# A change to a kernel

A Trainium2 kernel in raw Bass. Each change is traced through the code before it is run; then its result is given, and at the end why.

## The inputs

From the reference program:

~~~python
kernel_name = 'mk_conv_seq_d2_conv_nchw1024_r4_e644af'
~~~

The reference program's inputs, by name, type and shape:

~~~text
x: float32 [4, 256, 16, 16]
L0_conv_w1: float32 [64, 256, 1, 1]
L0_conv_gn1_scale: float32 [64]
L0_conv_gn1_bias: float32 [64]
L0_conv_w_off: float32 [27, 64, 3, 3]
L0_conv_b_off: float32 [27]
L0_conv_w2: float32 [64, 64, 3, 3]
L0_conv_gn2_scale: float32 [64]
L0_conv_gn2_bias: float32 [64]
L0_conv_w3: float32 [256, 64, 1, 1]
L0_conv_gn3_scale: float32 [256]
L0_conv_gn3_bias: float32 [256]
L1_conv_w1: float32 [64, 256, 1, 1]
L1_conv_peg_w: float32 [64, 1, 3, 3]
L1_conv_peg_b: float32 [64]
L1_conv_w2: float32 [64, 64, 3, 3]
L1_conv_w3: float32 [256, 64, 1, 1]
L1_conv_bn1_g: float32 [64]
L1_conv_bn1_b: float32 [64]
L1_conv_bn1_m: float32 [64]
L1_conv_bn1_v: float32 [64]
L1_conv_bn2_g: float32 [64]
L1_conv_bn2_b: float32 [64]
L1_conv_bn2_m: float32 [64]
L1_conv_bn2_v: float32 [64]
L1_conv_bn3_g: float32 [256]
L1_conv_bn3_b: float32 [256]
L1_conv_bn3_m: float32 [256]
L1_conv_bn3_v: float32 [256]
~~~

## The kernel

This version passes the check below. Parts that the changes do not touch are left out, as marked.

~~~python
from contextlib import ExitStack
import concourse.bass as bass
from concourse import mybir
P = 128
B, C, H, W = 4, 256, 16, 16
HALVES = 2
B2 = B // HALVES
N = H * W
CB = 64
TAPS = 9
OFF = 3 * TAPS
OFF_ROWS = 32
CH = C // P
PIX = B2 * N
NQ = N // P
T = B2 * NQ
ROWS_Q = H // NQ
PER_SLOT = 3
SLOT_OF = (1, 2, 0)
TURNS = TAPS // PER_SLOT
TAPS_A = 5
BANK = 512
V_MAIN = BANK // CB
UNITS = T * HALVES
ROOT_AT, NORMALISE_AT = 20, 22
WHOLE = UNITS - HALVES
THIRDS = tuple((i, j) for i in range(WHOLE) for j in range(TURNS)) + tuple(
    (WHOLE + h, j) for j in range(TURNS) for h in range(HALVES))
def third_after(t, k):
    return THIRDS.index((HALVES * t + 1, k // PER_SLOT)) + 1
def products_before(i, j):
    return i + 1 if i < WHOLE else WHOLE + HALVES * j + i - WHOLE + 1
HP, WP = H + 2, W + 2
EPS = 1e-5
QMAX = float(2 ** 15 - 1)
LEAST_MAX = 1e-12
ROUND = 1.5 * 2.0 ** 23
SQRT2 = 1.4142135623730951
LEAST_POWER = 2.0 ** -14
# ... lines 40 to 44 left out
ALU = mybir.AluOpType
ACT = mybir.ActivationFunctionType
AX_X = mybir.AxisListType.X
(V_GN1S, V_GN1B, V_GN2S, V_GN2B, V_GN3S, V_GN3B, V_PEGB, V_BOFF, V_BNG, V_BNB, V_BNM, V_BNV) = (
    0, 1, 2, 3, 4, 8, 12, 13, 14, 18, 22, 26)
V_COLS = 30
Q_W1, Q_PEG, Q_W2, Q_W3 = 0, CH * CB, CH * CB + TAPS, CH * CB + TAPS + TAPS * CB
Q_COLS = Q_W3 + C
C_FOLD, C_COORD, C_ID, C_AVG8, C_DEV8 = 0, CB, CB + H, CB + H + P, CB + H + 2 * P
C_COLS = C_DEV8 + P
PIECES = ((0, 0, 0, 2), (0, 1, 0, 2), (1, 0, 0, 2), (1, 1, 0, 2))
IDLE = (7, 2, 3, 4, 8, 5, 1, 7, 7, 5, 0, 6, 0, 6, 0, 2, 0, 3)
def build(nc, x, first, pairs, consts, woff, grid, w2, w3, wq, out):
    with ExitStack() as ctx:
        def sb(name, shape, dt=F32):
            return ctx.enter_context(nc.sbuf_tensor(name, shape, dt))
        def ps(name, shape):
            return ctx.enter_context(nc.psum_tensor(name, shape, F32))
        def sem(name):
            return ctx.enter_context(nc.semaphore(name))
# ... lines 65 to 78 left out
        w2_sb = sb("w2_sb", [P, TAPS * CB])
# ... lines 80 to 85 left out
        feat = sb("feat", [P, B2, HP, WP])
        feat_flat = sb("feat_flat", [P, PIX])
        om_sb = sb("om_sb", [P, PIX])
        omt_sb = sb("omt_sb", [P, B2, NQ, HALVES, OFF_ROWS])
# ... lines 90 to 93 left out
        v_sb = sb("v_sb", [P, B, NQ, TAPS, CB])
        feat2 = sb("feat2", [P, B2, N])
        spent = [g_cols[0][h][:].rearrange("p k n -> p (k n)") for h in range(HALVES)]
        SIZE = CH * PIX * HALVES
        def pieces(t):
            return t.rearrange("p (c b h n) -> p c b h n", c=CH, b=B2, h=HALVES)
# ... lines 100 to 133 left out
        slot = [ps(f"slot{i}", [P, 2 * BANK]) for i in range(3)]
        acc = [ps(f"acc{b2}", [P, BANK]) for b2 in range(B2)]
        small = [slot[2][:, BANK * b2:BANK * b2 + BANK] for b2 in range(B2)]
        first_in, pairs_in, consts_in, woff_in, grid_in, w2_in, w3_in, wq_in, stored = (
            sem(n) for n in ("first_in", "pairs_in", "consts_in", "woff_in", "grid_in", "w2_in", "w3_in", "wq_in", "stored"))
# ... lines 139 to 150 left out
        gn_ready = sem("gn_ready")
        feat_ready = sem("feat_ready")
        flat_ready = sem("flat_ready")
# ... lines 154 to 156 left out
        omt_done = sem("omt_done")
        omt_ready = sem("omt_ready")
        mask_ready = sem("mask_ready")
        diff_ready = sem("diff_ready")
# ... lines 161 to 164 left out
        v_done = sem("v_done")
        v_ready = sem("v_ready")
        g_ready = sem("g_ready")
        turned = sem("turned")
        g_copied = sem("g_copied")
        sampled = sem("sampled")
# ... lines 171 to 190 left out
        block = ctx.enter_context(nc.Block())
        def window(tile, b2, k):
            dy, dx = k // 3, k % 3
            return tile[:, b2, dy:dy + H, dx:dx + W]
        def inner(tile, b2):
            return tile[:, b2, 1:1 + H, 1:1 + W]
        def image(t):
            return t.rearrange("p (y x) -> p y x", y=H)
        def conv3_out(c, h, b2):
            if b2 == 1 and c == 0:
                return acc[h][:, 0:N]
            bank = c * (1 - b2)
            return slot[h][:, BANK * bank:BANK * bank + N]
        def vars_of(b2):
            return acc[0][:, 0:4] if b2 == 0 else slot[1][:, BANK:BANK + 4]
        def sums_of(n, b2):
            return acc[0][:, N:N + 8] if n == 3 else small[b2][:, 0:8]
        spread = [small[0][:, P + P * b2:2 * P + P * b2] for b2 in range(B2)]
        def rows(h):
            return slice(CB * h, CB * h + CB)
        def flat(t):
            return t.rearrange("p h n -> p (h n)")
# ... lines 213 to 215 left out
        def _(sp):
# ... lines 217 to 222 left out
            sp.dma_start(grid_sb[:], grid).then_inc(grid_in, 16)
            sp.dma_start(consts_sb[:], consts).then_inc(consts_in, 16)
            sp.dma_start(w2_sb[:], w2).then_inc(w2_in, 16)
            sp.dma_start(wq_sb[:], wq).then_inc(wq_in, 16)
            sp.dma_start(w3_sb[:], w3).then_inc(w3_in, 16)
# ... lines 228 to 234 left out
        def _(pool):
            nc.gpsimd.memset(feat[:], 0.0).then_inc(pads_zero, 1)
            for t in pads:
                nc.gpsimd.memset(t[:], 0.0).then_inc(pads_zero, 1)
            for b2 in range(B2):
                pool.wait_ge(feat_ready, b2 + 1)
                nc.gpsimd.tensor_copy(image(feat_flat[:, N * b2:N * b2 + N]), inner(feat, b2)).then_inc(flat_ready, 1)
            pool.wait_ge(wq_ready, 1)
            nc.gpsimd.tensor_tensor(
                pegq[:], fold.unsqueeze(1).to_broadcast([P, TAPS, CB]),
                wqb[:, Q_PEG:Q_PEG + TAPS].unsqueeze(2).to_broadcast([P, TAPS, CB]), ALU.mult).then_inc(placed, 1)
        @block.tensor
        def _(pe):
            def idle(n, bank):
                for _ in range(n):
                    nc.tensor.matmul(bank, zeros[:, 0:P], zeros[:], start=True, stop=True)
# ... lines 251 to 253 left out
            def conv1(b2):
                for c in range(CH):
                    pe.wait_ge(x_in[b2][c], 16)
                    for h in range(HALVES):
                        mm = nc.tensor.matmul(acc[b2][rows(h), 0:N], w1_sb[:, c, :], x_sb[:, c, b2, h, :],
                                              start=(c == 0), stop=(c == CH - 1))
                mm.then_inc(conv1_done, 1)
            def pair_sums(n, b2):
                pe.wait_ge(mv_ready, n)
                nc.tensor.matmul(sums_of(n, b2)[:, 0:2], avg2, mv[:, b2, 0, :], start=True, stop=True)
                nc.tensor.matmul(sums_of(n, b2)[:, 4:5], dev2, mv[:, b2, 0, 0:1], start=True, stop=True
                                 ).then_inc(sums_done, 1)
            pe.wait_ge(first_in, 16)
            conv1(0)
            idle(IDLE[1], spare)
            pe.wait_ge(pairs_in, 16)
            pair_sums(1, 0)
            conv1(1)
            idle(IDLE[2], spare)
            pair_sums(2, 1)
            def om_step(b2, s):
                for p in range(2):
                    k = s + TAPS_A * p
                    if k < TAPS:
                        mm = nc.tensor.matmul(slot[0][CB * p:CB * p + CB, BANK * b2:BANK * b2 + N],
                                              woff_sb[:, k, :], window(feat, b2, k), start=(s == 0),
                                              stop=(k in (TAPS_A - 1, TAPS - 1)))
                return mm
            def om_turn(b2):
                pe.wait_ge(om_ready, b2 + 1)
                pe.wait_ge(om_rest_ready, b2 + 1)
                for q in range(NQ):
                    at = N * b2 + P * q
                    mm = nc.tensor.matmul(slot[1][:, BANK * b2 + CB * q:BANK * b2 + CB * q + CB],
                                          om_sb[:, at:at + P], fold, start=True, stop=True)
                mm.then_inc(omt_done, 1)
            pe.wait_ge(woff_in, 16)
            for b2 in range(B2):
                pe.wait_ge(feat_ready, b2 + 1)
                for s in range(TAPS_A):
                    mm = om_step(b2, s)
                    if b2 == 1 and s == 1:
                        pe.wait_ge(consts_in, 16)
                        om_turn(0)
                mm.then_inc(om_done, 1)
            v_banks = [small[0], small[1], acc[0][:], acc[1][:]]
            pe.wait_ge(w2_in, 16)
            def make_v(i):
                b2, q, h = i // 4, i // 2 % 2, i % 2
                pe.wait_ge(flat_ready, b2 + 1)
                if i >= 4:
                    pe.wait_ge(v_ready, i - 3)
                at = N * b2 + P * q
                lhs = feat_flat[rows(h), at:at + P]
                nc.tensor.matmul(v_banks[i % 4], lhs, w2_sb[rows(h), 0:BANK], start=True, stop=True
                                 ).then_inc(v_done, 1)
            def make_last_v(i):
                b2, q, h = i // 4, i // 2 % 2, i % 2
                at = BANK * h + CB * (i // 2)
                return nc.tensor.matmul(slot[0][:, at:at + CB], feat_flat[rows(h), N * b2 + P * q:N * b2 + P * q + P],
                                        w2_sb[rows(h), BANK:TAPS * CB], start=True, stop=True)
            for i in range(4):
                make_v(i)
            om_turn(1)
            for i in range(4):
                make_last_v(i)
            for i in range(4, 2 * T):
                make_v(i)
                mm = make_last_v(i)
            mm.then_inc(v_done, 1)
            def turn(n):
                i, j = THIRDS[n]
                pe.wait_ge(g_ready, products_before(i, j))
                if n < TURNS:
                    pe.wait_ge(v_ready, (5, 6, 2 * T + 1)[n])
                else:
                    pe.wait_ge(g_copied, n - TURNS + 1)
                for k in range(PER_SLOT * j, PER_SLOT * j + PER_SLOT):
                    for q in range(NQ):
                        at = CB * (NQ * (k - PER_SLOT * j) + q)
                        for r in range(HALVES):
                            mm = nc.tensor.transpose(
                                slot[SLOT_OF[n % TURNS]][:, BANK * r + at:BANK * r + at + CB],
                                g_rows[i % 3][rows(r), k, ROWS_Q * q:ROWS_Q * q + ROWS_Q, :],
                                ident[rows(r), CB * r:CB * r + CB])
                mm.then_inc(turned, 1)
            def sample(t, first_tap, last_tap):
                b2, at = t // NQ, P * (t % NQ)
                for k in range(first_tap, last_tap + 1):
                    pe.wait_ge(g_copied, third_after(t, k))
                    for q in range(NQ):
                        for h in range(HALVES):
                            mm = nc.tensor.matmul(
                                acc[b2][rows(h), at:at + P], v_sb[:, B2 * h + b2, q, k, :],
                                g_cols[t][h][:, NQ * k + q, :],
                                start=(k == 0 and q == 0), stop=(k == TAPS - 1 and q == NQ - 1))
                return mm
            def turns(first, last):
                for n in range(first, last + 1):
                    turn(n)
            turns(0, 5)
            sample(0, 0, 4)
            turns(6, 8)
            sample(0, 5, 6)
            turns(9, 11)
            sample(0, 7, 8)
            sample(1, 0, 3)
            turns(12, 14)
            sample(1, 4, 6)
            turns(15, 17)
            sample(1, 7, 8).then_inc(sampled, 1)
            sample(2, 0, 3)
            turns(18, 20)
            pair_sums(3, 0)
            sample(2, 4, 6)
            turns(21, 23)
            sample(2, 7, 8)
            sample(3, 0, 1)
            def conv3(b2):
                pe.wait_ge(feat2_ready, b2 + 1)
                for c in range(CH):
                    if b2 == 1 and c == 1:
                        pe.wait_ge(norm3_ready, 2)
                    for h in range(HALVES):
                        mm = nc.tensor.matmul(conv3_out(c, h, b2), w3_sb[rows(h), h, P * c:P * c + P],
                                              feat2[rows(h), b2, :], start=True, stop=True)
                    mm.then_inc(conv3_done, 1)
            def eight_means(b2):
                pe.wait_ge(mv_ready, 4 + 2 * b2)
                nc.tensor.matmul(small[b2][:, 8:12], avg8, mv[:, b2, :, 0], start=True, stop=True)
                nc.tensor.matmul(small[b2][:, 12:16], dev8, mv[:, b2, :, 0], start=True, stop=True
                                 ).then_inc(sums_done, 1)
                nc.tensor.matmul(vars_of(b2), avg8, mv[:, b2, :, 1], start=True, stop=False,
                                 skip_group_check=True)
            def eight_vars(b2):
                pe.wait_ge(sq_ready, b2 + 1)
                nc.tensor.matmul(vars_of(b2), avg8, dev_sb[:, b2, :], start=False, stop=True,
                                 skip_group_check=True
                                 ).then_inc(sq_done, 1)
            def spread_max(n, b2):
                biased = n >= 3
                if biased:
                    pe.wait_ge(raw_ready, B2 * (n - 3) + b2 + 1)
                else:
                    pe.wait_ge(max_ready, B2 * (n - 1) + b2 + 1)
                nc.tensor.matmul(spread[b2] if biased else small[b2][:, P:2 * P],
                                 mx[:, n, b2:b2 + 1].to_broadcast([P, P]), ident, start=not biased, stop=True, is_transpose=not biased,
                                 skip_group_check=True).then_inc(max_spread, 1)
            def spread_bias(n):
                pe.wait_ge(quot_ready, CH * B2 + B2 * (n - 3) + 1)
                nc.tensor.matmul(small[0][:, P:P + B2 * P].rearrange("p (b n) -> p b n", b=B2),
                                 bn_off[:, n - 3:n - 2].to_broadcast([P, P]),
                                 ident.unsqueeze(1).to_broadcast([P, B2, P]),
                                 start=True, stop=False, skip_group_check=True)
            pe.wait_ge(w3_in, 16)
            pe.wait_ge(g_copied, len(THIRDS))
            conv3(0)
            sample(3, 2, 6)
            eight_means(0)
            sample(3, 7, 8).then_inc(sampled, 1)
            eight_vars(0)
            pair_sums(5, 1)
            pe.wait_ge(std_ready, 4)
            idle(IDLE[4], acc[0][:])
            conv3(1)
            pe.wait_ge(norm3_ready, 3)
            idle(IDLE[5], slot[0][:, BANK:2 * BANK])
            pe.wait_ge(half_read, 1)
            eight_means(1)
            idle(IDLE[6], slot[0][:, BANK:2 * BANK])
            eight_vars(1)
            spread_max(1, 0)
# ... lines 426 to 428 left out
            for b2 in range(B2):
                for part, ready in ((n1_lo, lo_ready), (n1_hi, hi_ready)):
                    if part is n1_hi or b2 == 1:
                        idle(IDLE[14 + (part is n1_hi) + 2 * b2 - 1], spare)
                    for c in range(CH):
                        pe.wait_ge(ready, CH * b2 + c + 1)
                        for h in range(HALVES):
                            mm = nc.tensor.matmul(acc[b2][rows(h), 0:N], wqb[:, Q_W1 + CB * c:Q_W1 + CB * c + CB],
                                                  part[:, c, b2, h, :], start=(part is n1_lo and c == 0),
                                                  stop=(part is n1_hi and c == CH - 1))
                mm.then_inc(qconv_done, 1)
                if b2 == 1:
                    spread_max(2, 0)
# ... lines 442 to 444 left out
            def parts_ready(n, b2):
                pe.wait_ge(lo_ready, CH * B2 + HALVES * (B2 * (n - 2) + b2 + 1))
                pe.wait_ge(hi_ready, CH * B2 + HALVES * (B2 * (n - 2) + b2 + 1))
            def window_conv(weights, pad, n):
                spread_bias(n + 1)
                for b2 in range(B2):
                    parts_ready(n, b2)
                    for k in range(TAPS):
                        for h in range(HALVES):
                            mm = nc.tensor.matmul(acc[b2][rows(h), 0:N], weights(k), window(pad[:, b2], h, k),
                                                  start=(k == 0), stop=(k == TAPS - 1))
                    mm.then_inc(qconv_done, 1)
                spread_max(n + 1, 0)
                idle(IDLE[10 + 2 * (n - 2)], spare)
# ... lines 459 to 463 left out
            for c in range(CH):
                for b2 in range(B2):
                    parts_ready(4, b2)
                    nc.tensor.matmul(slot[c][:, BANK * b2:BANK * b2 + BANK], wqb[:, Q_W3 + P * c:Q_W3 + P * c + P],
                                     flat(n4[:, b2]), start=True, stop=True).then_inc(qconv_done, 1)
        @block.scalar
        def _(a):
            a.dma_start(x_sb[:, 0, 0], x_v[0, 0]).then_inc(x_in[0][0], 16)
            nc.scalar.preload_act_table(ACT.Sqrt)
            a.wait_ge(bn_var_ready, 1)
            nc.scalar.activation(bn_std[:], bn_std[:], ACT.Sqrt).then_inc(bn_std_ready, 1)
            def root(done, b2):
                a.wait_ge(var_ready, done)
                nc.scalar.activation(std[:, b2, 0:1], var[:, b2, 0:1], ACT.Sqrt, bias=eps_sb[:, 0:1]
                                     ).then_inc(std_ready, 1)
            def normalise(done, b2, dst, src, ready):
                a.wait_ge(gn_ready, 2 * done)
                nc.scalar.activation(dst, src, ACT.Relu, bias=gn_bias[:, b2, 0:1], scale=gn_scale[:, b2, 0:1]
                                     ).then_inc(ready, 1)
            root(1, 0)
            a.wait_ge(pads_zero, 1)
            normalise(1, 0, inner(feat, 0), image(acc[0][:, 0:N]), feat_ready)
            root(2, 1)
            normalise(2, 1, inner(feat, 1), image(acc[1][:, 0:N]), feat_ready)
            def copy_om_rest(b2):
                a.wait_ge(om_done, b2 + 1)
                nc.scalar.activation(om_sb[CB:P, N * b2:N * b2 + N], slot[0][CB:P, BANK * b2:BANK * b2 + N],
                                     ACT.Copy).then_inc(om_rest_ready, 1)
            def make_mask(b2):
                a.wait_ge(omt_ready, b2 + 1)
                nc.scalar.activation(mask[:, b2], omt_sb[:, b2, :, :, 2 * TAPS:OFF], ACT.Sigmoid
                                     ).then_inc(mask_ready, 1)
            def copy_omt(b2):
                a.wait_ge(omt_done, b2 + 1)
                nc.scalar.activation(omt_sb[:, b2].rearrange("p q h o -> p (q h o)"),
                                     slot[1][:, BANK * b2:BANK * b2 + NQ * CB], ACT.Copy).then_inc(omt_ready, 1)
                make_mask(b2)
            def distance(t):
                a.wait_ge(diff_ready, t - 1)
                v = hats[:, t].rearrange("p h a k y -> p (h a k y)")
                nc.scalar.activation(v, v, ACT.Abs).then_inc(abs_ready, 1)
                a.wait_ge(abs_ready, t - 1)
                nc.scalar.activation(v, v, ACT.Relu, bias=one_sb[:, 0:1], scale=-1.0).then_inc(relu1_ready, 1)
            v_banks = [small[0], small[1], acc[0][:], acc[1][:]]
            def copy_v(i):
                b2, q, h = i // 4, i // 2 % 2, i % 2
                a.wait_ge(v_done, i + 1)
                nc.scalar.activation(v_sb[:, B2 * h + b2, q, 0:V_MAIN, :].rearrange("p k o -> p (k o)"),
                                     v_banks[i % 4], ACT.Copy).then_inc(v_ready, 1)
            copy_om_rest(0)
            nc.scalar.preload_act_table(ACT.Sigmoid)
            make_mask(0)
            copy_om_rest(1)
            for i in range(2 * T):
                copy_v(i)
                if i == 3:
                    copy_omt(1)
            a.wait_ge(v_done, 2 * T + 1)
            for h in range(HALVES):
                last = nc.scalar.activation(v_sb[:, B2 * h:B2 * h + B2, :, V_MAIN, :],
                                            slot[0][:, BANK * h:BANK * h + T * CB].rearrange(
                                                "p (b q o) -> p b q o", b=B2, q=NQ), ACT.Copy)
            last.then_inc(v_ready, 1)
            def copy_g(n):
                i, j = THIRDS[n]
                per = PER_SLOT * NQ
                a.wait_ge(turned, n + 1)
                src = slot[SLOT_OF[n % TURNS]][:].rearrange("p (r n) -> p r n", r=HALVES)[:, :, 0:per * CB]
                dst = g_cols[i // HALVES][i % HALVES][:, per * j:per * j + per, :]
                nc.scalar.activation(dst.rearrange("p k (r n) -> p k r n", r=HALVES),
                                     src.rearrange("p r (k n) -> p k r n", k=per), ACT.Copy).then_inc(g_copied, 1)
            for n in range(len(THIRDS)):
                copy_g(n)
                if n == 8:
                    distance(2)
                if n == 11:
                    distance(3)
                    nc.scalar.preload_act_table(ACT.Sqrt)
                if n == 14:
                    a.wait_ge(wq_in, 16)
                    nc.scalar.activation(wq_sign[:], wq_sb[:], ACT.Sign).then_inc(sign_ready, 1)
                if n == ROOT_AT:
                    root(3, 0)
                if n == NORMALISE_AT:
                    normalise(3, 0, feat2[:, 0, :], acc[0][:, 0:N], feat2_ready)
            def norm3(b2, pieces3=(0, 1, 2)):
                a.wait_ge(gn_ready, 2 * (4 + 2 * b2))
                for i in pieces3:
                    c, h = i // HALVES, i % HALVES
                    nc.scalar.activation(y0[:, c, b2, h, :], conv3_out(c, h, b2),
                                         ACT.Identity, bias=gn_bias[:, b2, i:i + 1], scale=gn_scale[:, b2, i:i + 1]
                                         ).then_inc(norm3_ready, 1)
            def relu0(b2):
                a.wait_ge(sum_ready, 4 * b2 + 4)
                nc.scalar.activation(flat(y0[:, 0, b2]), flat(y0[:, 0, b2]), ACT.Relu).then_inc(relu_ready, 1)
            def root4(b2):
                a.wait_ge(sums_done, 4 + 2 * b2)
                nc.scalar.activation(dev_sb[:, b2, :], small[b2][:, 12:16], ACT.Square).then_inc(sq_ready, 1)
                a.wait_ge(sq_done, b2 + 1)
                nc.scalar.activation(std[:, b2, :], vars_of(b2), ACT.Sqrt, bias=eps_sb[:, 0:1]
                                     ).then_inc(std_ready, 1)
# ... lines 565 to 573 left out
            def high_part(dst, src, done):
                a.wait_ge(quot_ready, done)
                nc.scalar.activation(dst, src, ACT.Copy, scale=256.0).then_inc(hi_ready, 1)
            def byte(t, n, dt):
                return t.bitcast(dt).rearrange("p (n e) -> p n e", e=4)[:, :, n]
# ... lines 579 to 582 left out
            def high_parts(n, dst):
                for b2 in range(B2):
                    for h in range(HALVES):
                        src = byte(q2[rows(h), N * b2:N * b2 + N], 1, I8)
                        high_part(dst(b2, h), image(src) if n < 4 else src, CH * B2 + B2 * (n - 2) + b2 + 1)
# ... lines 588 to 602 left out
        def _(dve):
            count = [0]
            def settle(ins):
                count[0] += 1
                ins.then_inc(chain, 1)
                dve.wait_ge(chain, count[0])
            def before_next(ins):
                count[0] += 1
                ins.then_inc(chain, 1)
            tt, ts, stt = nc.vector.tensor_tensor, nc.vector.tensor_scalar, nc.vector.scalar_tensor_tensor
            nc.vector.memset(zeros[:], 0.0).then_inc(zeros_ready, 1)
            nc.vector.memset(eps_sb[:], EPS)
            nc.vector.memset(zero_sb[:], 0.0)
# ... lines 616 to 618 left out
            ts(bn_std[:], vec[:, V_BNV:V_BNV + 4], EPS, None, ALU.add).then_inc(bn_var_ready, 1)
            def moments(b2):
                settle(nc.vector.bn_stats(stats[:, b2, 0, :], acc[b2][:, 0:N]))
                nc.vector.bn_aggr(mv[:, b2, 0, :], stats[:, b2, 0, :]).then_inc(mv_ready, 1)
            def pair_var(done, b2):
                dve.wait_ge(sums_done, done)
                sums = sums_of(done, b2)
                ts(var[:, b2, 0:1], sums[:, 4:5], sums[:, 4:5], sums[:, 1:2], ALU.mult, ALU.add
                   ).then_inc(var_ready, 1)
            def pair_scale(done, b2, gamma, beta):
                before_next(tt(mean_gamma[:, b2, 0:1], sums_of(done, b2)[:, 0:1], vec[:, gamma:gamma + 1], ALU.mult))
                dve.wait_ge(std_ready, done)
                settle(nc.vector.reciprocal(rstd[:, b2, 0:1], std[:, b2, 0:1]))
                tt(gn_scale[:, b2, 0:1], rstd[:, b2, 0:1], vec[:, gamma:gamma + 1], ALU.mult).then_inc(gn_ready, 1)
                stt(gn_bias[:, b2, 0:1], mean_gamma[:, b2, 0:1], rstd[:, b2, 0:1], vec[:, beta:beta + 1], ALU.mult,
                    ALU.subtract, reverse1=True).then_inc(gn_ready, 1)
            dve.wait_ge(conv1_done, 1)
            moments(0)
            pair_var(1, 0)
            pair_scale(1, 0, V_GN1S, V_GN1B)
            dve.wait_ge(conv1_done, 2)
            moments(1)
            pair_var(2, 1)
            pair_scale(2, 1, V_GN1S, V_GN1B)
            def add_grid(b2):
                dve.wait_ge(om_done, b2 + 1)
                stt(om_sb[0:CB, N * b2:N * b2 + N], slot[0][0:CB, BANK * b2:BANK * b2 + N],
                    vec[0:CB, V_BOFF:V_BOFF + 1], grid_sb[:, N * b2:N * b2 + N], ALU.add, ALU.add
                    ).then_inc(om_ready, 1)
            def differences(t):
                dve.wait_ge(omt_ready, t // NQ + 1)
                return tt(hats[:, t].rearrange("p h a k y -> p h (a k) y"),
                          omt_sb[:, t // NQ, t % NQ, :, 0:2 * TAPS].unsqueeze(3).to_broadcast(
                              [P, HALVES, 2 * TAPS, H]),
                          coord.unsqueeze(1).unsqueeze(1).to_broadcast([P, HALVES, 2 * TAPS, H]), ALU.subtract)
            def make_hats(t):
                v = hats[:, t].rearrange("p h a k y -> p (h a k y)")
                settle(ts(v.bitcast(I32), v.bitcast(I32), 0x7FFFFFFF, None, ALU.bitwise_and))
                ts(v, v, 1.0, 1.0, ALU.min, ALU.subtract).then_inc(hats_made, 1)
            def apply_mask(t):
                if t < NQ:
                    dve.wait_ge(hats_made, t + 1)
                else:
                    dve.wait_ge(relu1_ready, t - 1)
                dve.wait_ge(mask_ready, t // NQ + 1)
                tt(hats[:, t, :, 1], hats[:, t, :, 1],
                   mask[:, t // NQ, t % NQ].unsqueeze(3).to_broadcast([P, HALVES, TAPS, H]), ALU.mult
                   ).then_inc(hats_ready, 1)
            def make_g(i, first_tap=0, last_tap=TAPS - 1):
                t, h = i // HALVES, i % HALVES
                taps = slice(first_tap, last_tap + 1)
                shape = [P, last_tap + 1 - first_tap, H, W]
                dve.wait_ge(hats_ready, t + 1)
                if i >= 3:
                    dve.wait_ge(turned, TURNS * (i - 2))
                tt(g_rows[i % 3][:, taps], hats[:, t, h, 1, taps].unsqueeze(3).to_broadcast(shape),
                   hats[:, t, h, 0, taps].unsqueeze(2).to_broadcast(shape), ALU.mult).then_inc(g_ready, 1)
            dve.wait_ge(grid_in, 16)
            dve.wait_ge(consts_in, 16)
            add_grid(0)
            dve.wait_ge(bn_std_ready, 1)
            settle(nc.vector.reciprocal(bn_std[:], bn_std[:]))
            settle(tt(bn_inv[:], bn_std[:], vec[:, V_BNG:V_BNG + 4], ALU.mult))
            settle(tt(bn_off[:], bn_inv[:], vec[:, V_BNM:V_BNM + 4], ALU.mult))
            settle(tt(bn_off[:], vec[:, V_BNB:V_BNB + 4], bn_off[:], ALU.subtract))
            settle(stt(bn_off[:, 0:1], bn_inv[:, 0:1], vec[:, V_PEGB:V_PEGB + 1], bn_off[:, 0:1], ALU.mult, ALU.add))
            settle(ts(bn_minus[:], bn_off[:, 0:2], -1.0, None, ALU.mult))
            dve.wait_ge(omt_done, 1)
            nc.vector.tensor_copy(omt_sb[:, 0].rearrange("p q h o -> p (q h o)"), slot[1][:, 0:NQ * CB]
                                  ).then_inc(omt_ready, 1)
            settle(differences(0))
            make_hats(0)
            add_grid(1)
            apply_mask(0)
            make_g(0)
            make_g(1)
            settle(differences(1))
            make_hats(1)
            apply_mask(1)
            make_g(2)
            differences(2).then_inc(diff_ready, 1)
            make_g(3)
            differences(3).then_inc(diff_ready, 1)
            apply_mask(2)
            make_g(4)
            make_g(5)
            apply_mask(3)
            def make_third(j, h):
                make_g(WHOLE + h, PER_SLOT * j, PER_SLOT * j + PER_SLOT - 1)
            make_third(0, 0)
            make_third(0, 1)
            make_third(1, 0)
            make_third(1, 1)
            dve.wait_ge(sampled, 1)
            moments(0)
            make_third(2, 0)
            pair_var(3, 0)
            make_third(2, 1)
            pair_scale(3, 0, V_GN2S, V_GN2B)
            dve.wait_ge(wq_in, 16)
            settle(ts(wq_mag[:].bitcast(I32), wq_sb[:].bitcast(I32), 0x7FFFFFFF, None, ALU.bitwise_and))
            settle(ts(wq_mag[:], wq_mag[:], SQRT2, 1e-20 * SQRT2, ALU.mult, ALU.add))
            settle(ts(wq_mag[:].bitcast(I32), wq_mag[:].bitcast(I32), 0x7F800000, None, ALU.bitwise_and))
            settle(ts(wq_mag[:], wq_mag[:], LEAST_POWER, 1.0, ALU.max, ALU.min))
            dve.wait_ge(sign_ready, 1)
            tt(wqb[:], wq_mag[:], wq_sign[:], ALU.mult).then_inc(wq_ready, 1)
            def eight_moments(b2):
                for c in range(CH):
                    dve.wait_ge(conv3_done, CH * b2 + c + 1)
                    for h in range(HALVES):
                        last = nc.vector.bn_stats(stats[:, b2, HALVES * c + h, :],
                                                  conv3_out(c, h, b2))
                    settle(last)
                    for i in range(HALVES * c, HALVES * c + HALVES):
                        last = nc.vector.bn_aggr(mv[:, b2, i, :], stats[:, b2, i, :])
                last.then_inc(mv_ready, 1)
            def eight_scale(b2):
                dve.wait_ge(sq_ready, b2 + 1)
                before_next(tt(mean_gamma[:, b2, :], small[b2][:, 8:12], vec[:, V_GN3S:V_GN3S + CH * HALVES],
                               ALU.mult))
                dve.wait_ge(std_ready, 4 + 2 * b2)
                settle(nc.vector.reciprocal(rstd[:, b2, :], std[:, b2, :]))
                tt(gn_scale[:, b2, :], rstd[:, b2, :], vec[:, V_GN3S:V_GN3S + CH * HALVES], ALU.mult
                   ).then_inc(gn_ready, 1)
                settle(tt(dev_sb[:, b2, :], rstd[:, b2, :], mean_gamma[:, b2, :], ALU.mult))
                tt(gn_bias[:, b2, :], vec[:, V_GN3B:V_GN3B + CH * HALVES], dev_sb[:, b2, :], ALU.subtract
                   ).then_inc(gn_ready, 1)
            def norm3(b2):
                dve.wait_ge(gn_ready, 2 * (4 + 2 * b2))
                ts(y0[:, 1, b2, 1, :], conv3_out(1, 1, b2), gn_scale[:, b2, 3:4],
                   gn_bias[:, b2, 3:4], ALU.mult, ALU.add).then_inc(half_read, 1)
            def add_residual(b2, order):
                for i, normed in order:
                    c, h = i // HALVES, i % HALVES
                    if normed:
                        dve.wait_ge(norm3_ready, 3 * b2 + normed)
                    else:
                        dve.wait_ge(half_read, b2 + 1)
                    last = nc.vector.tensor_tensor_reduce(y0[:, c, b2, h, :], y0[:, c, b2, h, :], x_sb[:, c, b2, h, :],
                                                          1.0, 0.0, ALU.add, ALU.max, piece_max[:, b2, i:i + 1])
                    last.then_inc(sum_ready, 1)
            def largest(b2):
                dve.wait_ge(sum_ready, 4 * b2 + 4)
                nc.vector.tensor_reduce(mx[:, 1, b2:b2 + 1], piece_max[:, b2, :], AX_X, ALU.max
                                        ).then_inc(max_ready, 1)
                return ts(flat(y0[:, 1, b2]), flat(y0[:, 1, b2]), 0.0, None, ALU.max)
            def first_half_max(n, floor):
                dve.wait_ge(max_spread, B2 * (n - 1) + 1)
                settle(nc.vector.tensor_reduce(first_max[:, n:n + 1], small[0][:, P:2 * P], AX_X, ALU.max))
                settle(ts(first_scale[:, n:n + 1], first_max[:, n:n + 1], floor, 1.0 / QMAX, ALU.max, ALU.mult))
            def make_scale_of_both(n):
                dve.wait_ge(max_spread, B2 * n)
                settle(nc.vector.tensor_tensor_reduce(unused[:], small[0][:, P:P + B2 * P],
                                                      zero_sb[:].to_broadcast([P, B2 * P]), 1.0 / QMAX,
                                                      least_scale[:, 0:1], ALU.add, ALU.max,
                                                      q_scale[:, n:n + 1]))
                settle(nc.vector.reciprocal(q_inv[:, n:n + 1], q_scale[:, n:n + 1]))
            def make_scale(n):
                dve.wait_ge(max_spread, B2 * (n - 1) + 2)
                settle(nc.vector.tensor_tensor_reduce(unused[:, 0:P], small[1][:, P:2 * P],
                                                      zero_sb[:].to_broadcast([P, P]), 1.0 / QMAX,
                                                      first_scale[:, n:n + 1], ALU.add, ALU.max,
                                                      q_scale[:, n:n + 1]))
                settle(nc.vector.reciprocal(q_inv[:, n:n + 1], q_scale[:, n:n + 1]))
            eight_moments(0)
            dve.wait_ge(sampled, 2)
            moments(1)
            eight_scale(0)
# ... lines 787 to 800 left out
            def quotient(n, dst, src):
                ts(dst, src, q_inv[:, n:n + 1], ROUND, ALU.mult, ALU.add).then_inc(quot_ready, 1)
            def byte(t, n, dt):
                return t.bitcast(dt).rearrange("p (n e) -> p n e", e=4)[:, :, n]
            def low_part(dst, src, done):
                dve.wait_ge(quot_ready, done)
                nc.vector.tensor_copy(dst, src).then_inc(lo_ready, 1)
            def low1(i):
                b2, c = i // CH, i % CH
                low_part(flat(n1_lo[:, c, b2]), byte(flat(quot[:, c, b2]), 0, U8), i + 1)
# ... lines 811 to 823 left out
                def quotients(b2):
                    if n > 2:
                        dve.wait_ge(act_ready, B2 * (n - 3) + b2 + 1)
                    quotient(n, q2[:, N * b2:N * b2 + N], srcs[b2])
                def low_parts(b2):
                    for h in range(HALVES):
                        low = byte(q2[rows(h), N * b2:N * b2 + N], 0, U8)
                        low_part(dst(b2, h), image(low) if n < 4 else low, CH * B2 + B2 * (n - 2) + b2 + 1)
# ... lines 832 to 840 left out
            for b2 in range(B2):
                dve.wait_ge(qconv_done, b2 + 1)
                nc.vector.tensor_reduce(mx[:, 2, b2:b2 + 1], acc[b2][:, 0:N], AX_X, ALU.max,
                                        apply_absolute_value=True).then_inc(max_ready, 1)
                if b2 == 0:
                    settle(ts(q_floor[:], q_inv[:, 1:2], LEAST_MAX, None, ALU.mult))
# ... lines 847 to 875 left out
def kernel(**inputs):
# ... lines 877 to 884 left out
    def both(col, v):
        vec[:CB, col] = v
        vec[CB:, col] = v
# ... lines 888 to 933 left out
    args = [nc.dram_tensor(k, v.shape, F32, kind="ExternalInput").ap() for k, v in arrays.items()]
    out = nc.dram_tensor("out", (B, C, N), F32, kind="ExternalOutput").ap()
# ... lines 936 to 939 left out
~~~

## The check

Each version is built for the chip and then run in the instruction-level simulator with its race detector on. The run must end, and the outputs must be finite and agree with the reference within bounds. A version can fail by a data race, a semaphore race, a deadlock, NaN or inf, wrong values, a read of memory that it has not written, or a refusal by the build. The simulator fills memory that was never written with NaN and refuses most reads of bytes that still belong to an earlier tile.

## Change 1, to the kernel above

~~~diff
--- before.py
+++ after.py
@@ -22,14 +22,10 @@
 BANK = 512
 V_MAIN = BANK // CB
 UNITS = T * HALVES
-ROOT_AT, NORMALISE_AT = 20, 22
-WHOLE = UNITS - HALVES
-THIRDS = tuple((i, j) for i in range(WHOLE) for j in range(TURNS)) + tuple(
-    (WHOLE + h, j) for j in range(TURNS) for h in range(HALVES))
+ROOT_AT, NORMALISE_AT = 20, 21
+THIRDS = tuple((HALVES * t + h, j) for t in range(T) for j in range(TURNS) for h in range(HALVES))
 def third_after(t, k):
     return THIRDS.index((HALVES * t + 1, k // PER_SLOT)) + 1
-def products_before(i, j):
-    return i + 1 if i < WHOLE else WHOLE + HALVES * j + i - WHOLE + 1
 HP, WP = H + 2, W + 2
 EPS = 1e-5
 QMAX = float(2 ** 15 - 1)
@@ -194,6 +190,11 @@
             return tile[:, b2, dy:dy + H, dx:dx + W]
         def inner(tile, b2):
             return tile[:, b2, 1:1 + H, 1:1 + W]
+        def omt_of(b2):
+            return (slot[1] if b2 == 0 else acc[1])[:, 0:NQ * CB]
+        v_banks = (small[0], acc[0][:], slot[0][:, 0:BANK], small[1]) + (acc[1][:],) * B
+        def last_v_bank(b2):
+            return slot[1][:, BANK:BANK + B * CB] if b2 == 0 else acc[1][:, 0:B * CB]
         def image(t):
             return t.rearrange("p (y x) -> p y x", y=H)
         def conv3_out(c, h, b2):
@@ -270,7 +271,6 @@
             pair_sums(1, 0)
             conv1(1)
             idle(IDLE[2], spare)
-            pair_sums(2, 1)
             def om_step(b2, s):
                 for p in range(2):
                     k = s + TAPS_A * p
@@ -284,48 +284,47 @@
                 pe.wait_ge(om_rest_ready, b2 + 1)
                 for q in range(NQ):
                     at = N * b2 + P * q
-                    mm = nc.tensor.matmul(slot[1][:, BANK * b2 + CB * q:BANK * b2 + CB * q + CB],
+                    mm = nc.tensor.matmul(omt_of(b2)[:, CB * q:CB * q + CB],
                                           om_sb[:, at:at + P], fold, start=True, stop=True)
                 mm.then_inc(omt_done, 1)
             pe.wait_ge(woff_in, 16)
-            for b2 in range(B2):
+            def om(b2):
                 pe.wait_ge(feat_ready, b2 + 1)
                 for s in range(TAPS_A):
                     mm = om_step(b2, s)
-                    if b2 == 1 and s == 1:
-                        pe.wait_ge(consts_in, 16)
-                        om_turn(0)
                 mm.then_inc(om_done, 1)
-            v_banks = [small[0], small[1], acc[0][:], acc[1][:]]
-            pe.wait_ge(w2_in, 16)
             def make_v(i):
-                b2, q, h = i // 4, i // 2 % 2, i % 2
+                b2, q, h = i // B, i // 2 % 2, i % 2
                 pe.wait_ge(flat_ready, b2 + 1)
-                if i >= 4:
-                    pe.wait_ge(v_ready, i - 3)
                 at = N * b2 + P * q
                 lhs = feat_flat[rows(h), at:at + P]
-                nc.tensor.matmul(v_banks[i % 4], lhs, w2_sb[rows(h), 0:BANK], start=True, stop=True
+                nc.tensor.matmul(v_banks[i], lhs, w2_sb[rows(h), 0:BANK], start=True, stop=True
                                  ).then_inc(v_done, 1)
-            def make_last_v(i):
-                b2, q, h = i // 4, i // 2 % 2, i % 2
-                at = BANK * h + CB * (i // 2)
-                return nc.tensor.matmul(slot[0][:, at:at + CB], feat_flat[rows(h), N * b2 + P * q:N * b2 + P * q + P],
-                                        w2_sb[rows(h), BANK:TAPS * CB], start=True, stop=True)
-            for i in range(4):
-                make_v(i)
-            om_turn(1)
-            for i in range(4):
-                make_last_v(i)
-            for i in range(4, 2 * T):
-                make_v(i)
-                mm = make_last_v(i)
-            mm.then_inc(v_done, 1)
+            def make_last_v(b2):
+                pe.wait_ge(flat_ready, b2 + 1)
+                for i in range(B):
+                    q, h = i // 2, i % 2
+                    at = N * b2 + P * q
+                    mm = nc.tensor.matmul(last_v_bank(b2)[:, CB * i:CB * i + CB], feat_flat[rows(h), at:at + P],
+                                          w2_sb[rows(h), BANK:TAPS * CB], start=True, stop=True)
+                mm.then_inc(v_done, 1)
+            om(0)
+            pair_sums(2, 1)
+            pe.wait_ge(consts_in, 16)
+            om_turn(0)
+            pe.wait_ge(w2_in, 16)
+            make_v(0)
+            make_v(1)
+            make_v(2)
+            make_last_v(0)
+            pe.wait_ge(gn_ready, 4)
+            make_v(3)
+            om(1)
             def turn(n):
                 i, j = THIRDS[n]
-                pe.wait_ge(g_ready, products_before(i, j))
+                pe.wait_ge(g_ready, n + 1)
                 if n < TURNS:
-                    pe.wait_ge(v_ready, (5, 6, 2 * T + 1)[n])
+                    pe.wait_ge(v_ready, (4, 5, 5)[n])
                 else:
                     pe.wait_ge(g_copied, n - TURNS + 1)
                 for k in range(PER_SLOT * j, PER_SLOT * j + PER_SLOT):
@@ -351,24 +350,34 @@
             def turns(first, last):
                 for n in range(first, last + 1):
                     turn(n)
-            turns(0, 5)
-            sample(0, 0, 4)
+            turns(0, 1)
+            om_turn(1)
+            turn(2)
+            sample(0, 0, 2)
+            turns(3, 5)
+            pe.wait_ge(omt_ready, 2)
+            make_last_v(1)
+            sample(0, 3, 6)
+            for i in range(B, 2 * B):
+                pe.wait_ge(v_ready, i + 2)
+                make_v(i)
             turns(6, 8)
-            sample(0, 5, 6)
+            sample(0, 7, 8)
+            sample(1, 0, 0)
             turns(9, 11)
-            sample(0, 7, 8)
-            sample(1, 0, 3)
+            sample(1, 1, 6)
             turns(12, 14)
-            sample(1, 4, 6)
+            sample(1, 7, 8).then_inc(sampled, 1)
+            pe.wait_ge(v_ready, 2 * B + 2)
+            sample(2, 0, 0)
             turns(15, 17)
-            sample(1, 7, 8).then_inc(sampled, 1)
-            sample(2, 0, 3)
+            sample(2, 1, 6)
             turns(18, 20)
             pair_sums(3, 0)
-            sample(2, 4, 6)
+            sample(2, 7, 8)
+            sample(3, 0, 0)
             turns(21, 23)
-            sample(2, 7, 8)
-            sample(3, 0, 1)
+            sample(3, 1, 2)
             def conv3(b2):
                 pe.wait_ge(feat2_ready, b2 + 1)
                 for c in range(CH):
@@ -408,9 +417,8 @@
             pe.wait_ge(w3_in, 16)
             pe.wait_ge(g_copied, len(THIRDS))
             conv3(0)
-            sample(3, 2, 6)
+            sample(3, 3, 8).then_inc(sampled, 1)
             eight_means(0)
-            sample(3, 7, 8).then_inc(sampled, 1)
             eight_vars(0)
             pair_sums(5, 1)
             pe.wait_ge(std_ready, 4)
@@ -483,8 +491,6 @@
             root(1, 0)
             a.wait_ge(pads_zero, 1)
             normalise(1, 0, inner(feat, 0), image(acc[0][:, 0:N]), feat_ready)
-            root(2, 1)
-            normalise(2, 1, inner(feat, 1), image(acc[1][:, 0:N]), feat_ready)
             def copy_om_rest(b2):
                 a.wait_ge(om_done, b2 + 1)
                 nc.scalar.activation(om_sb[CB:P, N * b2:N * b2 + N], slot[0][CB:P, BANK * b2:BANK * b2 + N],
@@ -496,7 +502,7 @@
             def copy_omt(b2):
                 a.wait_ge(omt_done, b2 + 1)
                 nc.scalar.activation(omt_sb[:, b2].rearrange("p q h o -> p (q h o)"),
-                                     slot[1][:, BANK * b2:BANK * b2 + NQ * CB], ACT.Copy).then_inc(omt_ready, 1)
+                                     omt_of(b2), ACT.Copy).then_inc(omt_ready, 1)
                 make_mask(b2)
             def distance(t):
                 a.wait_ge(diff_ready, t - 1)
@@ -504,26 +510,27 @@
                 nc.scalar.activation(v, v, ACT.Abs).then_inc(abs_ready, 1)
                 a.wait_ge(abs_ready, t - 1)
                 nc.scalar.activation(v, v, ACT.Relu, bias=one_sb[:, 0:1], scale=-1.0).then_inc(relu1_ready, 1)
-            v_banks = [small[0], small[1], acc[0][:], acc[1][:]]
             def copy_v(i):
-                b2, q, h = i // 4, i // 2 % 2, i % 2
-                a.wait_ge(v_done, i + 1)
+                b2, q, h = i // B, i // 2 % 2, i % 2
+                a.wait_ge(v_done, i + 1 + (i >= B - 1) + (i >= B))
                 nc.scalar.activation(v_sb[:, B2 * h + b2, q, 0:V_MAIN, :].rearrange("p k o -> p (k o)"),
-                                     v_banks[i % 4], ACT.Copy).then_inc(v_ready, 1)
+                                     v_banks[i], ACT.Copy).then_inc(v_ready, 1)
+            def copy_last_v(b2):
+                a.wait_ge(v_done, (B, B + 2)[b2])
+                nc.scalar.activation(v_sb[:, b2:B:B2, :, V_MAIN, :],
+                                     last_v_bank(b2).rearrange("p (q h o) -> p h q o", q=NQ, h=HALVES), ACT.Copy
+                                     ).then_inc(v_ready, 1)
             copy_om_rest(0)
+            root(2, 1)
             nc.scalar.preload_act_table(ACT.Sigmoid)
             make_mask(0)
+            normalise(2, 1, inner(feat, 1), image(acc[1][:, 0:N]), feat_ready)
+            copy_v(0)
+            copy_v(1)
+            copy_v(2)
+            copy_last_v(0)
+            copy_v(3)
             copy_om_rest(1)
-            for i in range(2 * T):
-                copy_v(i)
-                if i == 3:
-                    copy_omt(1)
-            a.wait_ge(v_done, 2 * T + 1)
-            for h in range(HALVES):
-                last = nc.scalar.activation(v_sb[:, B2 * h:B2 * h + B2, :, V_MAIN, :],
-                                            slot[0][:, BANK * h:BANK * h + T * CB].rearrange(
-                                                "p (b q o) -> p b q o", b=B2, q=NQ), ACT.Copy)
-            last.then_inc(v_ready, 1)
             def copy_g(n):
                 i, j = THIRDS[n]
                 per = PER_SLOT * NQ
@@ -534,14 +541,22 @@
                                      src.rearrange("p r (k n) -> p k r n", k=per), ACT.Copy).then_inc(g_copied, 1)
             for n in range(len(THIRDS)):
                 copy_g(n)
+                if n == 1:
+                    copy_omt(1)
+                if n == 4:
+                    copy_last_v(1)
+                if n == 5:
+                    for i in range(B, 2 * B):
+                        copy_v(i)
                 if n == 8:
                     distance(2)
                 if n == 11:
                     distance(3)
-                    nc.scalar.preload_act_table(ACT.Sqrt)
                 if n == 14:
                     a.wait_ge(wq_in, 16)
                     nc.scalar.activation(wq_sign[:], wq_sb[:], ACT.Sign).then_inc(sign_ready, 1)
+                if n == 17:
+                    nc.scalar.preload_act_table(ACT.Sqrt)
                 if n == ROOT_AT:
                     root(3, 0)
                 if n == NORMALISE_AT:
@@ -638,8 +653,6 @@
             pair_scale(1, 0, V_GN1S, V_GN1B)
             dve.wait_ge(conv1_done, 2)
             moments(1)
-            pair_var(2, 1)
-            pair_scale(2, 1, V_GN1S, V_GN1B)
             def add_grid(b2):
                 dve.wait_ge(om_done, b2 + 1)
                 stt(om_sb[0:CB, N * b2:N * b2 + N], slot[0][0:CB, BANK * b2:BANK * b2 + N],
@@ -664,18 +677,59 @@
                 tt(hats[:, t, :, 1], hats[:, t, :, 1],
                    mask[:, t // NQ, t % NQ].unsqueeze(3).to_broadcast([P, HALVES, TAPS, H]), ALU.mult
                    ).then_inc(hats_ready, 1)
-            def make_g(i, first_tap=0, last_tap=TAPS - 1):
+            def make_g(i, j):
                 t, h = i // HALVES, i % HALVES
-                taps = slice(first_tap, last_tap + 1)
-                shape = [P, last_tap + 1 - first_tap, H, W]
+                taps = slice(PER_SLOT * j, PER_SLOT * j + PER_SLOT)
+                shape = [P, PER_SLOT, H, W]
                 dve.wait_ge(hats_ready, t + 1)
                 if i >= 3:
-                    dve.wait_ge(turned, TURNS * (i - 2))
+                    dve.wait_ge(turned, THIRDS.index((i - 3, j)) + 1)
                 tt(g_rows[i % 3][:, taps], hats[:, t, h, 1, taps].unsqueeze(3).to_broadcast(shape),
                    hats[:, t, h, 0, taps].unsqueeze(2).to_broadcast(shape), ALU.mult).then_inc(g_ready, 1)
             dve.wait_ge(grid_in, 16)
             dve.wait_ge(consts_in, 16)
             add_grid(0)
+            pair_var(2, 1)
+            dve.wait_ge(omt_done, 1)
+            nc.vector.tensor_copy(omt_sb[:, 0].rearrange("p q h o -> p (q h o)"), omt_of(0)
+                                  ).then_inc(omt_ready, 1)
+            before_next(differences(0))
+            pair_scale(2, 1, V_GN1S, V_GN1B)
+            make_hats(0)
+            apply_mask(0)
+            make_g(0, 0)
+            make_g(1, 0)
+            add_grid(1)
+            make_g(0, 1)
+            make_g(1, 1)
+            make_g(0, 2)
+            make_g(1, 2)
+            settle(differences(1))
+            make_hats(1)
+            apply_mask(1)
+            make_g(2, 0)
+            make_g(3, 0)
+            make_g(2, 1)
+            differences(2).then_inc(diff_ready, 1)
+            make_g(3, 1)
+            make_g(2, 2)
+            make_g(3, 2)
+            differences(3).then_inc(diff_ready, 1)
+            apply_mask(2)
+            for j in range(TURNS):
+                make_g(4, j)
+                make_g(5, j)
+            apply_mask(3)
+            dve.wait_ge(sampled, 1)
+            moments(0)
+            make_g(6, 0)
+            make_g(7, 0)
+            make_g(6, 1)
+            make_g(7, 1)
+            pair_var(3, 0)
+            make_g(6, 2)
+            pair_scale(3, 0, V_GN2S, V_GN2B)
+            make_g(7, 2)
             dve.wait_ge(bn_std_ready, 1)
             settle(nc.vector.reciprocal(bn_std[:], bn_std[:]))
             settle(tt(bn_inv[:], bn_std[:], vec[:, V_BNG:V_BNG + 4], ALU.mult))
@@ -683,38 +737,6 @@
             settle(tt(bn_off[:], vec[:, V_BNB:V_BNB + 4], bn_off[:], ALU.subtract))
             settle(stt(bn_off[:, 0:1], bn_inv[:, 0:1], vec[:, V_PEGB:V_PEGB + 1], bn_off[:, 0:1], ALU.mult, ALU.add))
             settle(ts(bn_minus[:], bn_off[:, 0:2], -1.0, None, ALU.mult))
-            dve.wait_ge(omt_done, 1)
-            nc.vector.tensor_copy(omt_sb[:, 0].rearrange("p q h o -> p (q h o)"), slot[1][:, 0:NQ * CB]
-                                  ).then_inc(omt_ready, 1)
-            settle(differences(0))
-            make_hats(0)
-            add_grid(1)
-            apply_mask(0)
-            make_g(0)
-            make_g(1)
-            settle(differences(1))
-            make_hats(1)
-            apply_mask(1)
-            make_g(2)
-            differences(2).then_inc(diff_ready, 1)
-            make_g(3)
-            differences(3).then_inc(diff_ready, 1)
-            apply_mask(2)
-            make_g(4)
-            make_g(5)
-            apply_mask(3)
-            def make_third(j, h):
-                make_g(WHOLE + h, PER_SLOT * j, PER_SLOT * j + PER_SLOT - 1)
-            make_third(0, 0)
-            make_third(0, 1)
-            make_third(1, 0)
-            make_third(1, 1)
-            dve.wait_ge(sampled, 1)
-            moments(0)
-            make_third(2, 0)
-            pair_var(3, 0)
-            make_third(2, 1)
-            pair_scale(3, 0, V_GN2S, V_GN2B)
             dve.wait_ge(wq_in, 16)
             settle(ts(wq_mag[:].bitcast(I32), wq_sb[:].bitcast(I32), 0x7FFFFFFF, None, ALU.bitwise_and))
             settle(ts(wq_mag[:], wq_mag[:], SQRT2, 1e-20 * SQRT2, ALU.mult, ALU.add))
~~~

### Trace

1. The diff in order.
   - Constants: NORMALISE_AT goes from 22 to 21. THIRDS is rebuilt as (2t+h, j) for all t. `products_before` and WHOLE go.
   - New helpers: `omt_of` (slot1 bank 0, acc1), an 8-entry `v_banks`, and `last_v_bank` (slot1 bank 1, acc1).
   - PE: `pair_sums(2, 1)` moves after `om(0)`. v tiles 0-3 and `make_last_v(0)` come before `om(1)`. `turn` waits g_ready n+1 and v_ready (4, 5, 5). `om_turn(1)`, `make_last_v(1)` and v tiles 4-7 sit among turns. Samples are resplit, and the sample(3) tail follows conv3(0).
   - ACT: root(2,1) and normalise(2,1) move later, copy_v and copy_last_v are reordered, copy_omt(1) runs at n=1, and the Sqrt preload moves to n=17.
   - DVE: pair 2 statistics come after add_grid(0), make_g works by thirds, and the bn block comes after all g work.

2. Names. `WHOLE` was used by `make_third`, which is removed with it. `v_banks` has 4+4 entries and is indexed 0..7. `omt_of(b2)` is [P,128], matching the flattened omt_sb slice NQ*CB=128. The printed uses are consistent.

3. THIRDS against production. By hand: (0,0),(1,0),(0,1),(1,1),(0,2),(1,2),(2,0),(3,0),(2,1),(3,1),(2,2),(3,2),(4,0)... DVE issues g(0,0), g(1,0), g(0,1), g(1,1), g(0,2), g(1,2), then 2,0; 3,0; 2,1; 3,1; 2,2; 3,2; then 4/5 alternating, and 6,0; 7,0; 6,1; 7,1; 6,2; 7,2. That is the same order, 24 increments, so `pe.wait_ge(g_ready, n + 1)` names the right product.

4. Is g_rows overwritten too early? g(3,0) waits turned index(0,0)+1=1, g(3,1) waits 3, g(4,0) waits 2, g(5,0) waits index(2,0)+1=7, g(6,0) waits 8, g(7,2) waits index(4,2)+1=17. Each is the turn that reads those taps of that ring slot. Matmuls complete in program order, so the count means what it says.

5. First banks on PE. om(0) writes slot0 bank 0. pair_sums(2,1) waits mv_ready 2 and writes small[1]. om_turn(0) waits om_ready 1 and om_rest_ready 1, then writes slot1 bank 0.
   - v0 goes to small[0]; its pair-1 readers precede add_grid(0) on DVE, and the gn_ready to feat_ready chain covers them.
   - v1 goes to acc0, whose readers are moments(0) and normalise(1), behind feat_ready 1.
   - v2 goes to slot0 bank 0, whose two readers were waited for in om_turn(0).
   - last_v(0) goes to slot1 bank 1, while DVE may read bank 0. These are different banks.

6. Can v3 hit small[1] while DVE reads the sums of pair 2? `pe.wait_ge(gn_ready, 4)` stands before it. In pair_scale(2,1) the sums read is `before_next`, then the reciprocal settles on the whole chain count, then the two gn increments follow. The last read is over by then.

7. om(1) writes slot0 bank 1 while ACT may copy v2 from bank 0: different banks. add_grid(1) reads partitions 0-63 and copy_om_rest(1) reads 64-127: different quadrants, which the Trainium skill's PSUM page says may be accessed together.

8. v semaphores. v_done: v0=1, v1=2, v2=3, last0=4, v3=5, last1=6, v4..v7=7..10. The copy_v waits `i + 1 + (i >= B - 1) + (i >= B)` give 1, 2, 3, 5, 7, 8, 9, 10. copy_last_v waits 4 and 6. v_ready: 1, 2, 3, last0=4, v3=5, last1=6, v4..v7=7..10.
   - turn(0) on slot1 needs last0 copied: 4. Its bank 0 was read by the omt copy, before g_ready 1.
   - turn(1) on slot2 needs v0 and v3: 5.
   - turn(2) on slot0 needs v2 and om(1)'s readers: v_ready 5 and the waits in om_turn(1) just before it.

9. acc1. om_turn(1) follows feat_ready 2 (normalise) and mv_ready 2 (moments(1)). make_last_v(1) waits omt_ready 2, which only ACT's copy of acc1 supplies, since DVE gave 1. make_v(4) waits v_ready 6, v5 waits 7, v7 waits 9. sample(2,0,0) waits v_ready 10. Each reuse follows its reader.

10. last_v layout. PE writes column 64*i with i=2q+h. ACT reads "(q h o) -> p h q o" into `v_sb[:, b2:B:B2, :, V_MAIN, :]`, batches b2 and b2+2, which is B2*h+b2. The shapes [P,2,2,64] agree. All four matmuls of a bank use start=True on disjoint columns and nothing accumulates, so cleared bits are harmless.

11. Accumulation groups in samples. acc0: sample(0) taps 0-2, 3-6, 7-8, then sample(1) 0, 1-6, 7-8. sample(1)'s start clears acc0's bits only after sample(0) is complete. acc1: sample(2) 0, 1-6, 7-8, then sample(3) 0, 1-2, 3-8. The groups do not overlap. pair_sums(3,0) starts in acc0 with sample(1) finished and read, by mv_ready 3. All nine taps occur once for each t.

12. Do samples wait for turns not yet issued? sample(0,0,2) needs copies 2; sample(0,3,6) needs up to 6, and turns 0-5 are issued. sample(1,0,0) needs 8 with 9 issued. sample(1,1,6) needs 12 with 12 issued. sample(2,0,0) needs 14 with 15. sample(2,1,6) needs 18 with 18. sample(3,0,0) needs 20 with 21. None waits ahead.

13. ACT cycles early. copy_om_rest(0) needs om_done 1. root(2,1) needs var_ready 2, from DVE after add_grid(0) and sums_done 2, both issued before om_turn(0). make_mask(0) needs omt_ready 1. normalise(2,1) needs gn_ready 4, whose std_ready 2 came earlier. copy_v(3) needs v3, behind gn_ready 4. copy_om_rest(1) needs om_done 2, behind feat_ready 2. No loop.

14. Middle cycles. copy_omt(1) after copy_g(1) needs om_turn(1), behind turn(1) and add_grid(1), which needs om(1) only. copy_last_v(1) after copy_g(4): PE's last_v(1) follows turn 5, which needs only g_copied 3. v4..v7 ping-pong after copy_g(5), and sample(0,3,6) needs exactly that sixth copy. distance(2) after copy_g(8) needs diff_ready 1, just after g(2,1). distance(3) needs diff_ready 2, after g(3,2). apply_mask(3) waits relu1_ready 2, after copy 11, and its turns need only g_ready 12.

15. Tail. DVE waits sampled 1 with 18 products made; PE needs 15 before it. pair_var(3,0) comes after product 22, and PE's pair_sums(3,0) needs 21. g(6,2) is 23, then pair_scale needs root after copy_g(20), then 24. normalise after copy_g(21) needs gn_ready 6; turn 21 needs product 22. Turn 23 alone needs 24. No cycle. normalise's acc0 read follows the sums read through gn_ready 6.

16. DVE same-engine hazard: `before_next(differences(0))` carries no wait, and make_hats(0) reads hats. Could that be stale? Inside pair_scale, settle(reciprocal) waits chain at the full count, including differences(0). Closed.

17. End of block. sampled reaches 2 after sample(3,3,8), which waits on nothing from DVE's moments(1). eight_means(0) starts vars in acc0 behind feat2_ready 1; nothing else starts in acc0 before eight_vars(0). The bn results, computed later, are still before wqb and all printed users. Sqrt is preloaded before root(3,0). Other bn users are in left-out lines (kernel partly left out).

18. Weighing. No fault was found. The riskiest new access is acc1 serving om_turn(1), last v, four v tiles and sample(2), closed by the omt_ready 2, v_ready i+2 and v_ready 10 waits. A pass is forecast, with remaining doubt in unseen lines.

Verdict before the run: it passes the check (chance of passing: 88 in 100).

### Result

The version failed with a data race.

~~~text
PsumBankConflict: PSUM bank conflict (core 0): PE WRITE(slot1) and the earlier PE WRITE(slot1) both use PSUM bank 3, partitions 0-31, and nothing orders them: the earlier instruction is PE instruction #39 and engine PE is only synchronized with PE instructions through #31. PSUM collision: two Tensor Engine matmuls from different row tiles (stationary operands at SBUF partitions 0 and 64, tiling mode 64x128) write the same PSUM bank quadrant (partitions 0-127 and 0-127) without ordering. The PE array runs different row tiles of one tiling mode concurrently; on trn2 this is NRT error 1004 (PSUM_COLLISION) at 4 or more fp32 columns per matmul and silently wrong sums at 1-2 columns.
Prior Instruction I-143 :  PE Matmult wait:S[flat_ready]>=1 out=[dt.float32@slot1_set+512:[[1024, 128], [1, 64]]] in=[dt.float32@w2_sb_set+512:[[576, 64], [1, 64]], dt.float32@feat_flat_set:[[512, 64], [1, 128]]] start_tensor_calc=True stop_tensor_calc=True tile_size=(64, 128) tile_position=(0, 0) 
Current Instruction I-144 :  PE Matmult out=[dt.float32@slot1_set+576:[[1024, 128], [1, 64]]] in=[dt.float32@w2_sb_set+37376:[[576, 64], [1, 64]], dt.float32@feat_flat_set+32768:[[512, 64], [1, 128]]] start_tensor_calc=True stop_tensor_calc=True tile_size=(64, 128) tile_position=(64, 0) 
~~~

## Trying a fix

The message names two TensorE writes into slot1's second bank (PSUM bank 3): I-143 at column 512 with operands at SBUF partition 0, and I-144 at 576 with operands at partition 64. They are `i = 0` and `i = 1` of `make_last_v(0)`. `h = i % 2` alternates the row tiles, while the change's `last_v_bank(b2)` puts all four results in one bank; before it, `BANK * h` separated them. Disjoint columns do not help, since row tiles run concurrently. `make_last_v(1)` has the same slip in acc[1]. A repair can order the two row tiles by completion, or part their banks. At the first call the other banks are taken or wanted by `om(1)`, so both h=0 products go first and a semaphore wait precedes the h=1 pair. Tiles v4 to v7 already wait for each copy, and `turn` uses one bank per `r`.

~~~diff
--- before.py
+++ after.py
@@ -160,4 +160,5 @@
         hats_ready = sem("hats_ready")
         v_done = sem("v_done")
+        last_v_half = sem("last_v_half")
         v_ready = sem("v_ready")
         g_ready = sem("g_ready")
@@ -303,5 +304,8 @@
             def make_last_v(b2):
                 pe.wait_ge(flat_ready, b2 + 1)
-                for i in range(B):
+                for i in (0, 2, 1, 3):
+                    if i == 1:
+                        mm.then_inc(last_v_half, 1)
+                        pe.wait_ge(last_v_half, b2 + 1)
                     q, h = i // 2, i % 2
                     at = N * b2 + P * q
~~~

Order 0, 2, 1, 3 keeps every column and product. The increment sits on the second h=0 matmul, so each wait, at 1 and then 2, needs only TensorE work already issued and cannot deadlock. `v_done` still rises once per call, on product 3, so the copy counts stand. One more semaphore is needed. The remaining risk is a conflict in the reordered acc[1] or sampling work, or in left-out lines, which this early stop hid. Chance of passing: 82 in 100.

The patched version passed the check.

The run confirms that both calls of `make_last_v` now pass and that the rest of the reordering ran clean behind them; the patched version was not run on a chip. The patch cures the fault, since the h=1 products start only after the h=0 products complete. It gives up the overlap of the two row tiles in each call. The wait of the second call was not tested alone.

## Why change 1 failed

The deciding rule is in the message and in the Trainium skill's PSUM page: different row tiles may not write one PSUM bank × quadrant at the same time, and software must order them. Each matmul writes 64 columns, so a chip would be harmed too (error 1004). Before the change, `at = BANK * h + CB * (i // 2)` in `make_last_v` gave each row tile its own bank of slot[0].

The trace in hindsight. Step 10 stopped short: "All four matmuls of a bank use start=True on disjoint columns and nothing accumulates, so cleared bits are harmless." It checked the has_written bits and the layout, but not the row tiles of the operands.

Step 5 compared last_v(0) only with the other engine's read of bank 0. Step 9 did the same for acc1: its waits order v4 to v7, but nothing ordered the four writes within `make_last_v(1)`. That second place was not reached before the first stopped the run; the patched version mends both. Step 18 named acc1 as the riskiest access, but not `slot[1]` bank 1, and the waits it lists do not order the row tiles inside `make_last_v`, so its word "closed" was wrong. The semaphore and product counts in steps 3, 4, 8, 12, 14 and 15 recount correctly.

To carry over. When a change repacks matmul outputs into fewer PSUM banks, list each matmul's operand start partition beside its bank: two 64-row tiles of one tiling mode at partitions 0 and 64 whose outputs share PSUM quadrants need separate banks, or a completion wait or an explicit drain between them, even on the one TensorE queue.
